# A change to a kernel

A Trainium2 kernel in raw Bass. Each change is traced through the code before it is run; then its result is given, and at the end why.

## The inputs

The reference program's inputs, by name, type and shape:

~~~text
x: float32 [8, 1024, 640]
ctx_2048: float32 [8, 64, 1024]
fside_Bx4x4_0: float32 [8, 4, 4]
L0_xattn_w_q: float32 [640, 640]
L0_xattn_w_k: float32 [1024, 640]
L0_xattn_w_v: float32 [1024, 640]
L0_xattn_w_k_ip: float32 [1024, 640]
L0_xattn_w_v_ip: float32 [1024, 640]
L0_xattn_w_out: float32 [640, 640]
L0_xattn_b_out: float32 [640]
~~~

## The kernel

This version passes the check below. Parts that the changes do not touch are left out, as marked.

~~~python
from contextlib import ExitStack
import concourse.bass as bass
from concourse import mybir
F32 = mybir.dt.float32
F32R = mybir.dt.float32r
ACT = mybir.ActivationFunctionType
ALU = mybir.AluOpType
AX = mybir.AxisListType
P = 128
HEADS, DH = 20, 32
NIP = 8
BOXES = 4
NEG = -10000.0
GRID = 32
GQ = 512
GT = GQ // P
LINE = 64
RING = 4
LOADS = 7
WRING = 5
Q_AHEAD = 2
def attention_kernel(nc, xT_dram, textT, ipT, bbox, w_q, w_k, w_v, w_k_ip, w_v_ip, w_out, b_out, grid_x, grid_y, outT):
    B, D, S = xT_dram.shape
    C, TT = textT.shape
    TI = ipT.shape[1]
    NTEXT = TT // B
    KEYS = NTEXT + NIP
    KD, KC = D // P, C // P
# ... lines 29 to 32 left out
    PAIRS = HEADS // 2
    HP = P // 2
# ... lines 35 to 37 left out
    BLOCKS = -(-TT // P)
    TAIL = TT - (BLOCKS - 1) * P
# ... lines 40 to 43 left out
    v_scratch = nc.dram_tensor("v_scratch", (TT, D), F32).ap()
    v_ip_scratch = nc.dram_tensor("v_ip_scratch", (TI, D), F32).ap()
    whole = ExitStack()
    with whole:
        def sb(name, shape, dt=F32, stack=whole):
            return stack.enter_context(nc.sbuf_tensor(name, shape, dt))
        def sem(name):
            return whole.enter_context(nc.semaphore(name))
# ... lines 52 to 54 left out
        wo_hi, wo_lo = sb("wo_hi", [P, KD, D], F32R), sb("wo_lo", [P, KD, D], F32R)
        xin = sb("xin", [P, 2, KD, GQ])
# ... lines 57 to 61 left out
        bias = sb("bias", [P, LINE])
# ... lines 63 to 66 left out
        x_loaded = [sem("x_loaded0"), sem("x_loaded1")]
        small_loaded, ident_zeroed, ident_made = sem("small_loaded"), sem("ident_zeroed"), sem("ident_made")
        xT_hi_done, xT_lo_done = sem("xT_hi_done"), sem("xT_lo_done")
        q_ready, q_hi_done, q_lo_done = sem("q_ready"), sem("q_hi_done"), sem("q_lo_done")
        k_zeroed, k_raw_loaded, k_hi_built, k_built = (sem(n) for n in ("k_zeroed", "k_raw_loaded", "k_hi_built", "k_built"))
        l_bank = bank[6:8]
        def wait(eng, s, value):
            if not (isinstance(value, int) and value <= 0):
                eng.wait_ge(s, value)
# ... lines 76 to 81 left out
        def x_hi_part(act, g, u, k):
            nc.scalar.activation(x_tile(xT_hi, k), xin[:, u, k, :], ACT.Copy).then_inc(xT_hi_done, 1)
        def x_lo_part(dve, g, u, k):
            dve.wait_ge(xT_hi_done, KD * g + k + 1)
            nc.vector.tensor_tensor(x_tile(xT_lo, k), xin[:, u, k, :], x_tile(xT_hi, k).bitcast(F32), ALU.subtract).then_inc(xT_lo_done, 1)
# ... lines 87 to 94 left out
        def q_hi_part(act, g, m):
            act.wait_ge(q_ready, KD * g + m + 1)
            nc.scalar.activation(qT_hi[:, m, :], l_bank[(m + 1) % 2][:], ACT.Copy).then_inc(q_hi_done, 1)
        def q_lo_part(dve, g, m):
            dve.wait_ge(q_hi_done, KD * g + m + 1)
            nc.vector.tensor_tensor(qT_lo[:, m, :], l_bank[(m + 1) % 2][:], qT_hi[:, m, :].bitcast(F32), ALU.subtract).then_inc(q_lo_done, 1)
        def k_head(t, j):
            return t[j * DH:(j + 1) * DH, :, j, :]
        def k_hi_part(act, b, raw=None):
            if raw is None:
                act.wait_ge(k_raw_loaded, 16 * b)
                raw = k_raw[:]
            for j in range(HPT):
                nc.scalar.activation(k_head(k_hi, j), raw[j * DH:(j + 1) * DH], ACT.Copy).then_inc(k_hi_built, 1)
        def k_lo_part(dve, b, raw=None):
            raw = k_raw[:] if raw is None else raw
            for j in range(HPT):
                dve.wait_ge(k_hi_built, HPT * b + j + 1)
                nc.vector.tensor_tensor(k_head(k_lo, j), raw[j * DH:(j + 1) * DH], k_head(k_hi, j).bitcast(F32), ALU.subtract).then_inc(k_built, 1)
        def load_k(sp, b):
            sp.dma_start(k_raw[:].rearrange("p m k -> p (m k)"), k_scratch[:, b, :]).then_inc(k_raw_loaded, 16)
        s_bank, t_bank, v_bank = bank[0:4], bank[2:4], bank[4:6]
        v_raw_loaded, v_zeroed, v_hi_built, v_built = (sem(n) for n in ("v_raw_loaded", "v_zeroed", "v_hi_built", "v_built"))
        score_ready, pT_ready, pv_ready, out_ready = (sem(n) for n in ("score_ready", "pT_ready", "pv_ready", "out_ready"))
        score_copied, exp_done, res_done, pT_hi_done, pv_moved, oT_hi_done = (
            sem(n) for n in ("score_copied", "exp_done", "res_done", "pT_hi_done", "pv_moved", "oT_hi_done"))
        max_done, sum_done, inv_done, pT_lo_done, pv_added, out_done = (
            sem(n) for n in ("max_done", "sum_done", "inv_done", "pT_lo_done", "pv_added", "out_done"))
        mask_added, max_subbed, prob_done, oT_lo_done = (sem(n) for n in ("mask_added", "max_subbed", "prob_done", "oT_lo_done"))
        last_max_subbed, last_prob_done = sem("last_max_subbed"), sem("last_prob_done")
        stored = [sem("stored0"), sem("stored1")]
        SPANS = ((0, NTEXT), (NTEXT, KEYS))
        def units_for_tile(t):
            return -(-(t + 1) * SW // 512)
        def tile(t):
# ... lines 130 to 132 left out
        def subtract_top(eng, t):
            for n, (k0, k1) in enumerate(SPANS):
                s = tile(t)[:, :, k0:k1]
                ins = eng.tensor_tensor(s, s, top[:, t, n, :].unsqueeze(2).broadcast_to([P, HEADS, k1 - k0]), ALU.subtract)
# ... lines 137 to 142 left out
        def score_unit(pe, g, n, b, new_batch):
            if n < 2:
                wait(pe, score_copied, UNITS * g)
            elif n < 4:
                wait(pe, pT_lo_done, PAIRS * g)
# ... lines 148 to 159 left out
        def copy_scores(act, g, u):
            act.wait_ge(score_ready, UNITS * g + u + 1)
            nc.scalar.activation(prob[:, u * 512:(u + 1) * 512], s_bank[u % 4][:], ACT.Copy).then_inc(score_copied, 1)
# ... lines 163 to 173 left out
        def sums(dve, g, t, n):
            dve.wait_ge(exp_done, GT * g + n + 1)
            for span, (k0, k1) in enumerate(SPANS):
                nc.vector.tensor_reduce(total[:, t, span, :], tile(t)[:, :, k0:k1], AX.X, ALU.add).then_inc(sum_done, 1)
            dve.wait_ge(sum_done, 2 * (GT * g + n + 1))
            nc.vector.reciprocal(inv[:, t, :, :], total[:, t, :, :]).then_inc(inv_done, 1)
        def add_mask(pool, g, t):
# ... lines 181 to 183 left out
            nc.gpsimd.tensor_tensor(ip, ip, m, ALU.add).then_inc(mask_added, 1)
# ... lines 185 to 187 left out
        def normalise(pool, g, t, shared, count):
            pool.wait_ge(inv_done, GT * g + turns(shared).index(t) + 1)
            scale_by_inv(nc.gpsimd, t).then_inc(prob_done, count)
        setup = ExitStack()
        with setup:
            tails = sb("tails", [P, KC, 2, TI], F32R, setup)
            ipT_parts = sb("ipT_parts", [P, KC, 2, TI], F32R, setup)
            w_raw = sb("w_raw", [P, LOADS, D], F32, setup)
            k_ip = sb("k_ip", [TI, D], F32, setup)
# ... lines 197 to 199 left out
            with ExitStack() as context:
                ctxT = sb("ctxT", [P, KC, 2, TT], F32R, context)
            ctxT_hi, ctxT_lo = ctxT[:, :, 0, :], ctxT[:, :, 1, :]
            v_text = sb("v_text", [P, BLOCKS, D], F32, setup)
            v_ip, v_ip_lo, v_tail_lo = (sb(n, [TI, D], F32, setup) for n in ("v_ip", "v_ip_lo", "v_tail_lo"))
            gx, gy = grid[:, 0:1], grid[:, 1:1 + TPB]
            ctx_raw = prob[:, 0:RING * (TT + TI)].rearrange("p (r t) -> p r t", r=RING)
            k_all = prob[:, RING * (TT + TI):RING * (TT + TI) + B * KD * KEYS].rearrange("p (b m k) -> p b m k", b=B, m=KD)
            in_y0 = RING * (TT + TI) + B * KD * KEYS
            inside_y = prob[:, in_y0:in_y0 + 2 * B * BOXES * TPB].rearrange("p (e n t) -> p e n t", e=2, t=TPB)
            any_in = inside_y[:, 1, 0:B, :]
            k_ip_lo = v_raw[0:TI, :]
            w_hi, w_lo = (t[:].rearrange("p m q -> p (m q)").rearrange("p (r d) -> p r d", r=RING) for t in (qT_hi, qT_lo))
            chunks = []
            for k in range(KC):
                chunks += [("k", k), ("k_ip", k)] if k < KC - 1 else [("k_ip", k), ("k", k)]
            chunks += [("q", k) for k in range(KD)]
            for k in range(KC):
                chunks += [("v_ip", k), ("v", k)]
            V0 = chunks.index(("v_ip", 0))
            WO0 = len(chunks)
            chunks += [("out", k) for k in (1, 2, 3, 4, 0)]
            weights = {"v": w_v, "k": w_k, "v_ip": w_v_ip, "k_ip": w_k_ip, "q": w_q, "out": w_out}
            key_chunks = [c for c in chunks if c[0] in ("k", "k_ip")]
            value_chunks = chunks[V0:WO0]
            def split_dst(c):
                name, k = chunks[c]
                if name == "q":
                    return wq_hi[:, k, :], wq_lo[:, k, :]
                if name == "out":
                    return wo_hi[:, k, :], wo_lo[:, k, :]
# ... lines 231 to 243 stand in the diff
            v_text_ready, v_ip_ready = sem("v_text_ready"), sem("v_ip_ready")
            k_text_act, k_text_dve, k_ipT_act = sem("k_text_act"), sem("k_text_dve"), sem("k_ipT_act")
            k_ip_moved, k_ip_added = sem("k_ip_moved"), sem("k_ip_added")
            v_ip_moved, v_ip_added = sem("v_ip_moved"), sem("v_ip_added")
            v_tail_moved, v_text_act, v_text_dve = sem("v_tail_moved"), sem("v_text_act"), sem("v_text_dve")
            mask_step, v_stored, k_stored = sem("mask_step"), sem("v_stored"), sem("k_stored")
            def wait_lo(eng, name, k):
                c = chunks.index((name, k))
                eng.wait_ge(w_lo_done[c % 2], c // 2 + 1)
            K_IP_BANKS = ((5, 0, 512), (6, 512, D))
# ... lines 254 to 258 left out
                    return (b0, 0, 0, WIDE), (b0 + 1, 0, WIDE, D)
                return (b0 + 1, NARROW, 0, NARROW), (b0 + 2, 0, NARROW, D)
            with nc.Block() as block:
                @block.sync
                def _(sp):
                    def load_chunk(c):
                        if c >= LOADS:
                            wait_lo(sp, *chunks[c - LOADS])
                        name, k = chunks[c]
# ... lines 268 to 274 stand in the diff
                        name, k = chunks[c]
                        load_chunk(c)
                        if name == ("k" if k < KC - 1 else "k_ip"):
                            load_ctx(k)
                        if (name, k) == ("k_ip", RING - 1):
                            sp.dma_start(bias[:, 0:KD], b_out).then_inc(small_loaded, 16)
                            sp.dma_start(boxes[:].rearrange("p n f -> p (n f)"),
                                         bbox.rearrange("(o b) m f -> o (b m f)", o=1).broadcast_to([P, B * BOXES * 4])).then_inc(small_loaded, 16)
                            sp.dma_start(gx, grid_x).then_inc(small_loaded, 16)
                            sp.dma_start(gy, grid_y).then_inc(small_loaded, 16)
                        if (name, k) == ("k", KC - 1):
                            sp.dma_start(xin[:, 0, :, :], x_half[0, 0]).then_inc(x_loaded[0], 16)
                    for c in range(V0, V0 + WRING):
                        load_chunk(c)
                    sp.dma_start(xin[:, 1, :, :], x_half[1, 0]).then_inc(x_loaded[1], 16)
                    for c in range(V0 + WRING, len(chunks)):
                        load_chunk(c)
                    sp.wait_ge(v_ip_added, 2)
                    sp.wait_ge(v_text_act, 1)
                    sp.wait_ge(v_text_dve, 1)
                    for h in range(2):
                        sp.dma_start(v_raw[h * KEYS:h * KEYS + NTEXT, :], v_text[0:NTEXT, 0, :]).then_inc(v_raw_loaded, 16)
                        sp.dma_start(v_raw[h * KEYS + NTEXT:(h + 1) * KEYS, :], v_ip[0:NIP, :]).then_inc(v_raw_loaded, 16)
                    sp.dma_start(v_ip_scratch, v_ip[:]).then_inc(v_stored, 16)
                    sp.wait_ge(v_text_act, 2)
                    sp.wait_ge(v_text_dve, 6)
                    sp.dma_start(v_scratch[0:(BLOCKS - 1) * P, :].rearrange("(i p) d -> p i d", p=P), v_text[:, 0:BLOCKS - 1, :]).then_inc(v_stored, 16)
                    sp.dma_start(v_scratch[(BLOCKS - 1) * P:TT, :], v_text[0:TAIL, BLOCKS - 1, :]).then_inc(v_stored, 16)
                    sp.wait_ge(v_raw_loaded, 64)
                    sp.wait_ge(v_stored, 48)
                @block.gpsimd
                def _(pool):
                    def lo_chunk(c):
                        hi, lo = split_dst(c)
                        pool.wait_ge(w_hi_done, c + 1)
                        nc.gpsimd.tensor_tensor(lo, w_raw[:, c % LOADS, :], hi.bitcast(F32), ALU.subtract).then_inc(w_lo_done[1], 1)
# ... lines 311 to 317 left out
                    ahead = [c for c in mine if c < V0 + WRING]
                    behind = [c for c in mine if V0 + WRING <= c < WO0]
                    for c in ahead:
                        lo_chunk(c)
# ... lines 322 to 326 left out
                    lo_chunk(behind[0])
                    sub_max(pool, 0, 2, 1)
                    lo_chunk(behind[1])
                    sub_max(pool, 0, 3, 1)
                    lo_chunk(behind[2])
                    normalise(pool, 0, 0, 0, 1)
                    lo_chunk(behind[3])
                    normalise(pool, 0, 1, 0, 1)
                    for c in behind[4:]:
                        lo_chunk(c)
                    normalise(pool, 0, 2, 0, 1)
                    normalise(pool, 0, 3, 0, 1)
                    for c in mine:
                        if c >= WO0:
                            lo_chunk(c)
                @block.scalar
                def _(act):
                    def round_chunk(c):
                        act.wait_ge(w_loaded[c % LOADS], 16 * (c // LOADS + 1))
# ... lines 346 to 354 stand in the diff
                            if value_chunks[n] == ("v", KC - 1):
                                act.wait_ge(v_text_ready, 3 * BLOCKS // 2)
                            elif value_chunks[n] == ("v_ip", KC - 1):
                                act.wait_ge(v_ip_ready, len(V_IP_BANKS))
                            else:
                                act.wait_ge(value_w_used, n + 1)
                        nc.scalar.activation(split_dst(c)[0], w_raw[:, c % LOADS, :], ACT.Copy).then_inc(w_hi_done, 1)
                    for c in range(V0):
                        name, k = chunks[c]
                        round_chunk(c)
# ... lines 365 to 373 stand in the diff
                            x_hi_part(act, 0, 0, k)
                    for n, (i, c0, c1) in enumerate(K_IP_BANKS):
                        act.wait_ge(k_ip_ready, n + 1)
                        nc.scalar.activation(k_ip_lo[:, c0:c1], bank[i][TI:P, 0:c1 - c0], ACT.Copy).then_inc(k_ip_moved, 1)
                    for m in range(0, KD, 2):
                        act.wait_ge(k_text_ready, m + 1)
                        nc.scalar.activation(k_all[:, :, m, 0:NTEXT], bank[m][:, 0:TT].rearrange("p (b k) -> p b k", b=B),
                                             ACT.Copy, scale=SCALE).then_inc(k_text_act, 1)
                    q_hi_part(act, 0, 0)
                    act.wait_ge(k_ipT_ready, 1)
                    nc.scalar.activation(k_all[:, :, :, NTEXT:KEYS].rearrange("p b m k -> p m b k"),
                                         bank[5][:, 0:KD * TI].rearrange("p (m b k) -> p m b k", b=B, k=NIP), ACT.Copy, scale=SCALE).then_inc(k_ipT_act, 1)
                    act.wait_ge(k_ipT_act, 1)
                    act.wait_ge(k_text_act, (KD + 1) // 2)
                    act.wait_ge(k_text_dve, KD // 2)
                    act.dma_start(k_scratch.rearrange("p b n -> p (b n)"), k_all.rearrange("p b m k -> p (b m k)")).then_inc(k_stored, 16)
                    act.wait_ge(k_zeroed, 2)
                    k_hi_part(act, 0, k_all[:, 0, :, :])
                    for m in range(1, KD):
                        q_hi_part(act, 0, m)
                        round_chunk(V0 + m - 1)
# ... lines 395 to 401 stand in the diff
                    exponentials(act, 0, 0, 0)
                    for n in range(3):
                        round_chunk(c + n)
                    exponentials(act, 0, 1, 0)
                    act.wait_ge(x_loaded[1], 16)
                    for k in range(2):
                        x_hi_part(act, 1, 1, k)
                    for n in range(3, 5):
# ... lines 410 to 418 left out
                    for n, (i, c0, c1) in enumerate(V_IP_BANKS):
                        act.wait_ge(v_ip_ready, n + 1)
                        nc.scalar.activation(v_ip_lo[:, c0:c1], bank[i][TI:P, 0:c1 - c0], ACT.Copy).then_inc(v_ip_moved, 1)
                    for i in range(2):
                        act.wait_ge(v_text_ready, 2 * i + 1)
                        wide, = (p for p in v_pieces(i) if p[3] - p[2] == WIDE)
                        nc.scalar.activation(v_text[:, i, wide[2]:wide[3]], bank[wide[0]][:, wide[1]:wide[1] + WIDE], ACT.Copy).then_inc(v_text_act, 1)
                    act.wait_ge(v_text_ready, 3 * BLOCKS // 2)
                    act.wait_ge(v_text_dve, BLOCKS - 1)
                    for i, at, c0, c1 in v_pieces(BLOCKS - 1):
# ... lines 429 to 434 stand in the diff
                        hi, lo = split_dst(c)
                        dve.wait_ge(w_hi_done, c + 1)
                        nc.vector.tensor_tensor(lo, w_raw[:, c % LOADS, :], hi.bitcast(F32), ALU.subtract).then_inc(w_lo_done[0], 1)
                    def make_mask():
                        steps = [0]
                        def step(ins):
                            ins.then_inc(mask_step, 1)
                            steps[0] += 1
# ... lines 443 to 458 left out
                        for n in range(BOXES):
                            nc.vector.tensor_scalar(mask_b[:, :, :, n], any_in, NEG, None, ALU.mult)
                            last = nc.vector.tensor_scalar(mask_b[:, :, :, BOXES + n], inside[:, :, n, :], 1.0, -NEG, ALU.subtract, ALU.mult)
                        step(last)
                    mine = [c for c in range(len(chunks)) if c % 2 == 0]
                    for c in range(V0):
                        name, k = chunks[c]
                        if c in mine:
                            lo_chunk(c)
# ... lines 468 to 476 stand in the diff
                            x_lo_part(dve, 0, 0, k)
                    for n, (i, c0, c1) in enumerate(K_IP_BANKS):
                        dve.wait_ge(k_ip_moved, n + 1)
                        nc.vector.tensor_tensor(k_ip[:, c0:c1], bank[i][0:TI, 0:c1 - c0], k_ip_lo[:, c0:c1], ALU.add).then_inc(k_ip_added, 1)
                    for m in range(1, KD, 2):
                        dve.wait_ge(k_text_ready, m + 1)
                        nc.vector.tensor_scalar(k_all[:, :, m, 0:NTEXT], bank[m][:, 0:TT].rearrange("p (b k) -> p b k", b=B),
                                                SCALE, None, ALU.mult).then_inc(k_text_dve, 1)
                    q_lo_part(dve, 0, 0)
                    k_lo_part(dve, 0, k_all[:, 0, :, :])
                    ahead = [c for c in mine if V0 <= c < V0 + WRING]
                    behind = [c for c in mine if V0 + WRING <= c < WO0]
                    for m in range(1, KD):
                        q_lo_part(dve, 0, m)
                    for c in ahead:
                        lo_chunk(c)
                    for t in range(GT):
                        maxima(dve, 0, t)
                    lo_chunk(behind[0])
                    sums(dve, 0, 0, 0)
                    lo_chunk(behind[1])
                    sums(dve, 0, 1, 1)
                    for k in range(2):
# ... lines 500 to 509 stand in the diff
                    for c in out_chunks:
                        lo_chunk(c)
                    for n, (i, c0, c1) in enumerate(V_IP_BANKS):
                        dve.wait_ge(v_ip_moved, n + 1)
                        nc.vector.tensor_tensor(v_ip[:, c0:c1], bank[i][0:TI, 0:c1 - c0], v_ip_lo[:, c0:c1], ALU.add).then_inc(v_ip_added, 1)
                    for i in range(BLOCKS - 1):
                        dve.wait_ge(v_text_ready, 2 if i < 2 else 5)
                        for bk, at, c0, c1 in reversed(v_pieces(i)):
                            if c1 - c0 == NARROW or i == BLOCKS - 2:
                                nc.vector.tensor_copy(v_text[:, i, c0:c1], bank[bk][:, at:at + c1 - c0]).then_inc(v_text_dve, 1)
                    for n, (i, at, c0, c1) in enumerate(v_pieces(BLOCKS - 1)):
# ... lines 521 to 526 stand in the diff
                        wait_lo(pe, "k", k)
                        hi, lo = place("k", k)
                        for m in range(KD):
                            rows = slice(m * P, (m + 1) * P)
                            ins = three(bank[m][:, 0:TT], hi[:, rows], lo[:, rows], ctxT_hi[:, k, :], ctxT_lo[:, k, :], k == 0, k == KC - 1)
                            if k == KC - 1:
                                ins.then_inc(k_text_ready, 1)
                        if k < KC - 1:
# ... lines 535 to 540 stand in the diff
                                ins = nc.tensor.matmul(bank[i][:, 0:c1 - c0], toks, w[:, c0:c1], start=k == 0 and part == 0, stop=k == KC - 1 and part == 1)
                            if k == KC - 1:
                                ins.then_inc(ready, 1)
                        if k < KC - 1:
                            ins.then_inc(used, 1)
                    def text_values(k):
                        wait_lo(pe, "v", k)
                        hi, lo = place("v", k)
                        for n in (2, 3, 0, 1) if k < KC - 1 else range(BLOCKS):
                            if k == 0 and n % 2 == 0:
                                pe.wait_ge(score_copied, UNITS if n == 0 else UNITS - 2)
                            for i, at, c0, c1 in v_pieces(n):
                                first = k == 0 and at == 0
                                last = k == KC - 1 and not (n % 2 == 0 and c0 > 0)
                                dst = bank[i][:, at:at + c1 - c0]
                                if n < BLOCKS - 1:
                                    toks = slice(n * P, (n + 1) * P)
                                    ins = three(dst, ctxT_hi[:, k, toks], ctxT_lo[:, k, toks], hi[:, c0:c1], lo[:, c0:c1], first, last)
# ... lines 559 to 564 left out
                        if k < KC - 1:
                            ins.then_inc(value_w_used, 1)
                    for k in range(KC):
                        pe.wait_ge(ctx_lo_done, k + 1)
                        if k < KC - 1:
                            text_keys(k)
                        ip_tokens("k_ip", k, K_IP_BANKS, key_w_used, k_ip_ready)
                    text_keys(KC - 1)
                    for m in range(KD):
# ... lines 574 to 581 left out
                        if m == 0:
                            pe.wait_ge(ident_made, 1)
                            pe.wait_ge(k_ip_added, 2)
                            for n in range(KD):
                                ins = nc.tensor.transpose(bank[5][:, n * TI:(n + 1) * TI], k_ip[:, n * P:(n + 1) * P], ident[0:TI, 0:TI])
# ... lines 587 to 589 left out
                    for k in range(KC):
# ... lines 591 to 599 left out
        res = sb("res", [P, 2, KD, GQ])
# ... lines 601 to 604 left out
        v_parts = sb("v_parts", [P, PAIRS, 2, HP], F32R)
        def own_rows(p):
            return (slice(0, HP), slice(HP, P)) if p % 2 == 0 else (slice(HP, P), slice(0, HP))
        def q_slot(s, ahead=Q_AHEAD):
            rest = KD - ahead
            return [(ahead + i // KD, i % KD) for i in range(s * rest, (s + 1) * rest)]
        def q_finished(s, ahead=Q_AHEAD):
            return [m for m, k in q_slot(s, ahead) if k == KD - 1]
# ... lines 613 to 616 left out
        with nc.Block() as block:
            @block.sync
            def _(sp):
                def load_v(b):
                    sp.wait_ge(v_built, 2 * b)
                    for h in range(2):
                        sp.dma_start(v_raw[h * KEYS:h * KEYS + NTEXT, :], v_scratch.rearrange("(b k) d -> b k d", b=B)[b]).then_inc(v_raw_loaded, 16)
                        sp.dma_start(v_raw[h * KEYS + NTEXT:(h + 1) * KEYS, :], v_ip_scratch.rearrange("(b k) d -> b k d", b=B)[b]).then_inc(v_raw_loaded, 16)
                def group(g, u, b, stores, loads):
                    if loads and u == 0:
                        sp.wait_ge(k_built, HPT * (b + 1))
                        load_k(sp, b + 1)
                    if loads and u == 1:
                        load_v(b + 1)
                    if loads:
                        sp.wait_ge(res_done, KD * (g + 1))
                        sp.wait_ge(xT_lo_done, KD * (g + 1))
                        sp.dma_start(xin[:, u, :, :], x_half[u, b + 1]).then_inc(x_loaded[u], 16)
# ... lines 635 to 637 left out
                def store(g, u, b, m):
                    sp.wait_ge(out_done, KD * g + m + 1)
                    sp.dma_start(out_half[u, b, m], res[:, u, m, :]).then_inc(stored[u], 16)
                group(0, 0, 0, False, True)
                group(1, 1, 0, True, True)
                with sp.Fori(1, B - 1) as b:
# ... lines 644 to 649 left out
                for u in range(2):
                    sp.wait_ge(stored[u], 16 * KD * NG // 2)
            @block.gpsimd
            def _(pool):
                def oT_part(g, m):
                    pool.wait_ge(oT_hi_done, KD * g + m + 1)
                    nc.gpsimd.tensor_tensor(oT_lo[:, m, :], o_raw[:, m % 2, :], oT_hi[:, m, :].bitcast(F32), ALU.subtract).then_inc(oT_lo_done, 1)
                def softmax(g, shared=0):
                    tiles = [(t, 1) for t in range(GT)] if not shared else [(t, 1 + t // (GT - 2)) for t in range(GT - 1)]
                    add_mask(pool, g, 0)
                    oT_part(g - 1, KD - 1)
                    add_mask(pool, g, 1)
                    add_mask(pool, g, 2)
                    for t, count in tiles:
                        sub_max(pool, g, t, count)
                        if t == 0:
# ... lines 666 to 679 stand in the diff
                    group(2 * b + 1)
                group(NG - 2)
                group(NG - 1, 1)
                oT_part(NG - 1, KD - 1)
            @block.scalar
            def _(act):
                def pT_part(g, p):
                    act.wait_ge(pT_ready, PAIRS * g + p + 1)
                    nc.scalar.activation(pT_hi[:, p % 2, :], t_bank[p % 2][:], ACT.Copy).then_inc(pT_hi_done, 1)
                def move_pv(g, p):
                    act.wait_ge(pv_ready, PAIRS * g + p + 1)
                    own, other = own_rows(p)
                    nc.scalar.activation(pv_part[own, :], v_bank[p % 2][other, :], ACT.Copy).then_inc(pv_moved, 1)
                def oT_part(g, m):
                    act.wait_ge(pv_added, PAIRS * g + 2 * m + 2)
                    nc.scalar.activation(oT_hi[:, m, :], o_raw[:, m % 2, :], ACT.Copy).then_inc(oT_hi_done, 1)
                def residual(g, u, b, m):
                    if m == 0:
                        wait(act, x_loaded[u], 16 * (b + 1))
                        wait(act, stored[u], 16 * KD * b)
                    nc.scalar.activation(res[:, u, m, :], xin[:, u, m, :], ACT.Identity, bias=bias[:, m:m + 1]).then_inc(res_done, 1)
                def v_hi_part(b):
                    act.wait_ge(v_zeroed, 1)
                    act.wait_ge(v_raw_loaded, 64 * (b + 1))
                    wait(act, pv_ready, PAIRS * GPB * b)
                    for j in range(2):
                        nc.scalar.activation(v_head(v_parts, 0, j), v_own(j), ACT.Copy).then_inc(v_hi_built, 1)
                def softmax(g, u, b, more, shared=0):
                    def split_x(k0, k1):
                        if more:
                            if k0 == 0:
                                act.wait_ge(x_loaded[1 - u], 16 * (b + u + 1))
# ... lines 712 to 721 left out
                        if n == 0:
                            split_x(3, KD)
                    for m in range(KD):
                        residual(g, u, b, m)
                    if u == 0:
                        v_hi_part(b)
                    elif more:
                        act.wait_ge(score_ready, UNITS * (g + 1))
                        k_hi_part(act, b + 1)
# ... lines 731 to 738 stand in the diff
                            oT_part(g, s - 1)
                        if more:
                            for m in q_finished(s, ahead):
                                q_hi_part(act, g + 1, m)
                        for p in (2 * s, 2 * s + 1):
# ... lines 744 to 756 stand in the diff
                with act.Fori(1, B - 1) as b:
                    group(2 * b, 0, b, True)
                    group(2 * b + 1, 1, b, True)
                group(NG - 2, 0, B - 1, True)
                group(NG - 1, 1, B - 1, False, 1)
                oT_part(NG - 1, KD - 1)
            @block.vector
            def _(dve):
                def pT_part(g, p):
                    dve.wait_ge(pT_hi_done, PAIRS * g + p + 1)
                    nc.vector.tensor_tensor(pT_lo[:, p % 2, :], t_bank[p % 2][:], pT_hi[:, p % 2, :].bitcast(F32), ALU.subtract).then_inc(pT_lo_done, 1)
                def add_pv(g, p):
                    m, own = p // 2, own_rows(p)[0]
                    if p % 2 == 0:
                        wait(dve, oT_lo_done, KD * g + max(m - 1, 0))
                    dve.wait_ge(pv_moved, PAIRS * g + p + 1)
                    nc.vector.tensor_tensor(o_raw[own, m % 2, :], v_bank[p % 2][own, :], pv_part[own, :], ALU.add).then_inc(pv_added, 1)
                def output(g, u, m):
                    if m == 0:
                        dve.wait_ge(res_done, KD * (g + 1))
                    dve.wait_ge(out_ready, KD * g + m + 1)
                    r = res[:, u, m, :]
                    nc.vector.tensor_tensor(r, l_bank[m % 2][:], r, ALU.add).then_inc(out_done, 1)
                def v_lo_part(b):
                    for j in range(2):
                        dve.wait_ge(v_hi_built, 2 * b + j + 1)
                        nc.vector.tensor_tensor(v_head(v_parts, 1, j), v_own(j), v_head(v_parts, 0, j).bitcast(F32), ALU.subtract).then_inc(v_built, 1)
                def softmax(g, u, b, more, shared=0):
                    def split_x(k0, k1):
                        if more:
                            for k in range(k0, k1):
                                x_lo_part(dve, g + 1, 1 - u, k)
                    for t in range(GT):
                        maxima(dve, g, t)
                        if t == 2:
                            split_x(0, 2)
# ... lines 793 to 796 left out
                    for n, t in enumerate(turns(shared)):
# ... lines 798 to 800 left out
                        sums(dve, g, t, n)
                        if shared and n == 3:
                            dve.wait_ge(inv_done, GT * (g + 1) - 1)
                            scale_by_inv(nc.vector, GT - 1).then_inc(last_prob_done, 1)
                        if n not in (1, 2):
                            output(g - 1, 1 - u, n + 1)
                    if u == 0:
                        v_lo_part(b)
                    elif more:
                        k_lo_part(dve, b + 1)
# ... lines 811 to 818 stand in the diff
                            for m in q_finished(s, ahead):
                                q_lo_part(dve, g + 1, m)
                        for p in (2 * s, 2 * s + 1):
                            add_pv(g, p)
                            if p + 2 < PAIRS:
                                pT_part(g, p + 2)
# ... lines 825 to 834 stand in the diff
                    group(2 * b + 1, 1, b, True)
                group(NG - 2, 0, B - 1, True)
                group(NG - 1, 1, B - 1, False, 1)
                for m in range(KD):
                    output(NG - 1, 1, m)
            @block.tensor
            def _(pe):
                def p_transpose(g, p, shared):
# ... lines 843 to 854 left out
                def pv_pair(g, p, b, new_batch):
                    if p == 0 and new_batch:
                        pe.wait_ge(v_built, 2 * (b + 1))
                    wait(pe, pv_added, PAIRS * g + max(p - 1, 0))
                    pe.wait_ge(pT_lo_done, PAIRS * g + p + 1)
                    v = v_parts[:, p, :, :].rearrange("p s c -> p (s c)")
                    nc.tensor.matmul(v_bank[p % 2][:], v, pT_hi[:, p % 2, :], start=True, stop=False)
                    nc.tensor.matmul(v_bank[p % 2][:], v, pT_lo[:, p % 2, :], start=False, stop=True).then_inc(pv_ready, 1)
                def out_tile(g, m, more=True):
                    if m >= 2:
                        pe.wait_ge(out_done, KD * g + m - 1)
                    elif more:
# ... lines 867 to 870 left out
                    for k in range(KD):
                        if m == 0:
                            pe.wait_ge(oT_lo_done, KD * g + k + 1)
                        ins = three(l_bank[m % 2][:], wo_hi[:, k, cols], wo_lo[:, k, cols], oT_hi[:, k, :], oT_lo[:, k, :], k == 0, k == KD - 1)
                    ins.then_inc(out_ready, 1)
                def scores(g, b, new_batch, more):
# ... lines 877 to 880 left out
                    if more:
                        for m in range(Q_AHEAD):
                            wait(pe, out_done, KD * g - (1 if m == 0 else 0))
                            q_steps(pe, g + 1, m)
                def values(g, b, new_batch, more, shared=0, ahead=Q_AHEAD):
                    p_transpose(g, 0, shared)
                    p_transpose(g, 1, shared)
                    for s in range(KD):
                        if more:
                            for m, k in q_slot(s, ahead):
                                if k == 0:
                                    pe.wait_ge(q_lo_done, KD * (g + 1) + m - 1)
                                q_steps(pe, g + 1, m, k, k + 1)
                        for p in (2 * s, 2 * s + 1):
                            pv_pair(g, p, b, new_batch)
                            if p + 2 < PAIRS:
                                p_transpose(g, p + 2, shared)
                def group(g, b, new_batch, more, shared=0):
                    scores(g, b, new_batch, more)
                    values(g, b, new_batch, more, shared)
                values(0, 0, True, True, ahead=3)
# ... lines 902 to 907 left out
                for m in range(KD):
                    out_tile(NG - 1, m, more=False)
# ... lines 910 to 939 left out
~~~

## The check

Each version is built for the chip and then run in the instruction-level simulator with its race detector on. The run must end, and the outputs must be finite and agree with the reference within bounds. A version can fail by a data race, a semaphore race, a deadlock, NaN or inf, wrong values, a read of memory that it has not written, or a refusal by the build. The simulator fills memory that was never written with NaN and refuses most reads of bytes that still belong to an earlier tile.

## Change 1, to the kernel above

~~~diff
--- before.py
+++ after.py
@@ -231,13 +231,16 @@
                 return place(name, k)
             def place(name, k):
                 if name in ("k", "k_ip"):
-                    s = key_chunks.index((name, k)) % RING
-                    return w_hi[:, s, :], w_lo[:, s, :]
+                    s = key_chunks.index((name, k)) % (RING + WRING)
+                    if s < RING:
+                        return w_hi[:, s, :], w_lo[:, s, :]
+                    return wo_hi[:, s - RING, :], wo_lo[:, s - RING, :]
                 s = value_chunks.index((name, k)) % WRING
                 return wo_hi[:, s, :], wo_lo[:, s, :]
             ctx_loaded = [sem(f"ctx_loaded{i}") for i in range(RING)]
             w_loaded = [sem(f"w_loaded{i}") for i in range(LOADS)]
             ctx_hi_done, ctx_lo_done = sem("ctx_hi_done"), sem("ctx_lo_done")
+            toks_hi_done, toks_lo_done = sem("toks_hi_done"), sem("toks_lo_done")
             w_hi_done, key_w_used, value_w_used = sem("w_hi_done"), sem("key_w_used"), sem("value_w_used")
             w_lo_done = [sem("w_lo_done_dve"), sem("w_lo_done_pool")]
             k_text_ready, k_ip_ready, k_ipT_ready = (sem(n) for n in ("k_text_ready", "k_ip_ready", "k_ipT_ready"))
@@ -268,7 +271,7 @@
                         sp.dma_start(w_raw[:, c % LOADS, :], weights[name][k * P:(k + 1) * P, :]).then_inc(w_loaded[c % LOADS], 16)
                     def load_ctx(k):
                         if k >= RING:
-                            sp.wait_ge(ctx_lo_done, k - RING + 1)
+                            sp.wait_ge(toks_lo_done, k - RING + 1)
                         sp.dma_start(ctx_raw[:, k % RING, 0:TT], textT[k * P:(k + 1) * P, :]).then_inc(ctx_loaded[k % RING], 16)
                         sp.dma_start(ctx_raw[:, k % RING, TT:TT + TI], ipT[k * P:(k + 1) * P, :]).then_inc(ctx_loaded[k % RING], 16)
                     for c in range(V0):
@@ -346,9 +349,12 @@
                         name, k = chunks[c]
                         if name in ("k", "k_ip"):
                             n = key_chunks.index((name, k))
-                            wait(act, key_w_used, n - RING + 1)
+                            wait(act, key_w_used, n - RING - WRING + 1)
                         elif name in ("v", "v_ip"):
                             n = value_chunks.index((name, k))
+                            if n == 0:
+                                act.wait_ge(k_ip_ready, len(K_IP_BANKS))
+                                act.wait_ge(k_text_ready, KD)
                             wait(act, value_w_used, n - WRING + 1)
                         elif name == "out":
                             n = max(n for n in range(len(value_chunks)) if n % WRING == k)
@@ -365,9 +371,9 @@
                         if name == ("k" if k < KC - 1 else "k_ip"):
                             raw = ctx_raw[:, k % RING, :]
                             act.wait_ge(ctx_loaded[k % RING], 32 * (k // RING + 1))
-                            nc.scalar.activation(ctxT_hi[:, k, :], raw[:, 0:TT], ACT.Copy)
+                            nc.scalar.activation(ctxT_hi[:, k, :], raw[:, 0:TT], ACT.Copy).then_inc(ctx_hi_done, 1)
                             nc.scalar.activation(tails[:, k, 0, :], raw[:, TT - TAIL:TT], ACT.Copy)
-                            nc.scalar.activation(ipT_parts[:, k, 0, :], raw[:, TT:TT + TI], ACT.Copy).then_inc(ctx_hi_done, 1)
+                            nc.scalar.activation(ipT_parts[:, k, 0, :], raw[:, TT:TT + TI], ACT.Copy).then_inc(toks_hi_done, 1)
                         if name == "q":
                             if k == 0:
                                 act.wait_ge(x_loaded[0], 16)
@@ -395,7 +401,7 @@
                     round_chunk(V0 + WRING - 1)
                     act.wait_ge(k_stored, 16)
                     act.wait_ge(k_built, HPT)
-                    act.wait_ge(ctx_lo_done, KC)
+                    act.wait_ge(toks_lo_done, KC)
                     for u in range(UNITS):
                         copy_scores(act, 0, u)
                     c = V0 + WRING
@@ -429,6 +435,7 @@
                         nc.scalar.activation(v_tail_lo[:, c0:c1], bank[i][TAIL:P, at:at + c1 - c0], ACT.Copy).then_inc(v_tail_moved, 1)
                     q_hi_part(act, 1, 0)
                     round_chunk(WO0 + 4)
+                    q_hi_part(act, 1, 1)
                 @block.vector
                 def _(dve):
                     def lo_chunk(c):
@@ -468,9 +475,10 @@
                         if name == ("k" if k < KC - 1 else "k_ip"):
                             raw = ctx_raw[:, k % RING, :]
                             dve.wait_ge(ctx_hi_done, k + 1)
-                            nc.vector.tensor_tensor(ctxT_lo[:, k, :], raw[:, 0:TT], ctxT_hi[:, k, :].bitcast(F32), ALU.subtract)
+                            nc.vector.tensor_tensor(ctxT_lo[:, k, :], raw[:, 0:TT], ctxT_hi[:, k, :].bitcast(F32), ALU.subtract).then_inc(ctx_lo_done, 1)
+                            dve.wait_ge(toks_hi_done, k + 1)
                             nc.vector.tensor_tensor(tails[:, k, 1, :], raw[:, TT - TAIL:TT], tails[:, k, 0, :].bitcast(F32), ALU.subtract)
-                            nc.vector.tensor_tensor(ipT_parts[:, k, 1, :], raw[:, TT:TT + TI], ipT_parts[:, k, 0, :].bitcast(F32), ALU.subtract).then_inc(ctx_lo_done, 1)
+                            nc.vector.tensor_tensor(ipT_parts[:, k, 1, :], raw[:, TT:TT + TI], ipT_parts[:, k, 0, :].bitcast(F32), ALU.subtract).then_inc(toks_lo_done, 1)
                             if k == KC - 3:
                                 make_mask()
                         if name == "q":
@@ -500,10 +508,10 @@
                         x_lo_part(dve, 1, 1, k)
                     lo_chunk(behind[2])
                     sums(dve, 0, 2, 2)
+                    lo_chunk(behind[3])
+                    sums(dve, 0, 3, 3)
                     for k in range(2, KD):
                         x_lo_part(dve, 1, 1, k)
-                    lo_chunk(behind[3])
-                    sums(dve, 0, 3, 3)
                     for c in behind[4:]:
                         lo_chunk(c)
                     out_chunks = [c for c in mine if c >= WO0]
@@ -521,6 +529,7 @@
                         dve.wait_ge(v_tail_moved, n + 1)
                         nc.vector.tensor_tensor(v_text[0:TAIL, BLOCKS - 1, c0:c1], bank[i][0:TAIL, at:at + c1 - c0], v_tail_lo[:, c0:c1], ALU.add).then_inc(v_text_dve, 1)
                     q_lo_part(dve, 1, 0)
+                    q_lo_part(dve, 1, 1)
                 @block.tensor
                 def _(pe):
                     def text_keys(k):
@@ -535,6 +544,7 @@
                             ins.then_inc(key_w_used, 1)
                     def ip_tokens(name, k, banks, used, ready):
                         wait_lo(pe, name, k)
+                        pe.wait_ge(toks_lo_done, k + 1)
                         toks = ipT_parts[:, k, :, :].rearrange("p s t -> p (s t)")
                         for n, (i, c0, c1) in enumerate(banks):
                             for part, w in enumerate(place(name, k)):
@@ -666,14 +676,22 @@
                             add_mask(pool, g, 3)
                     for t, count in tiles:
                         normalise(pool, g, t, shared, count)
-                def values(g):
+                def first_residual(m):
+                    if m == 0:
+                        pool.wait_ge(x_loaded[0], 16)
+                    nc.gpsimd.tensor_scalar(res[:, 0, m, :], xin[:, 0, m, :], bias[:, m:m + 1], None, ALU.add).then_inc(res_done, 1)
+                def values(g, residuals=False):
                     for m in range(KD - 1):
+                        if residuals:
+                            first_residual(m)
                         oT_part(g, m)
+                    if residuals:
+                        first_residual(KD - 1)
                 def group(g, shared=0):
                     softmax(g, shared)
                     values(g)
-                nc.gpsimd.memset(v_parts[:].rearrange("p n s c -> p (n s c)").bitcast(F32), 0.0).then_inc(v_zeroed, 1)
-                values(0)
+                nc.gpsimd.memset(v_parts[:, :, 0, :].bitcast(F32), 0.0).then_inc(v_zeroed, 1)
+                values(0, True)
                 group(1)
                 with pool.Fori(1, B - 1) as b:
                     group(2 * b)
@@ -731,8 +749,10 @@
                     if more:
                         for m in range(Q_AHEAD):
                             q_hi_part(act, g + 1, m)
-                def values(g, u, b, more, ahead=Q_AHEAD, residuals=False):
+                def values(g, u, b, more, ahead=Q_AHEAD, build=False):
                     pT_part(g, 0)
+                    if build:
+                        v_hi_part(b)
                     pT_part(g, 1)
                     for s in range(KD):
                         if s:
@@ -744,13 +764,9 @@
                             move_pv(g, p)
                             if p + 2 < PAIRS:
                                 pT_part(g, p + 2)
-                        if residuals:
-                            residual(g, u, b, s)
                 def group(g, u, b, more, shared=0):
                     softmax(g, u, b, more, shared)
                     values(g, u, b, more)
-                v_hi_part(0)
-                q_hi_part(act, 1, 1)
                 q_hi_part(act, 1, 2)
                 values(0, 0, 0, True, 3, True)
                 group(1, 1, 0, True)
@@ -811,8 +827,10 @@
                     if more:
                         for m in range(Q_AHEAD):
                             q_lo_part(dve, g + 1, m)
-                def values(g, more, ahead=Q_AHEAD):
+                def values(g, more, ahead=Q_AHEAD, build=False):
                     pT_part(g, 0)
+                    if build:
+                        v_lo_part(0)
                     pT_part(g, 1)
                     for s in range(KD):
                         if more:
@@ -825,10 +843,9 @@
                 def group(g, u, b, more, shared=0):
                     softmax(g, u, b, more, shared)
                     values(g, more)
-                v_lo_part(0)
-                q_lo_part(dve, 1, 1)
+                nc.vector.memset(v_parts[:, :, 1, :].bitcast(F32), 0.0)
                 q_lo_part(dve, 1, 2)
-                values(0, True, 3)
+                values(0, True, 3, True)
                 group(1, 1, 0, True)
                 with dve.Fori(1, B - 1) as b:
                     group(2 * b, 0, b, True)
~~~

### Trace

1. Hunks in order.
- `place`: key chunks rotate over 9 slots, 4 in `w_hi/w_lo` (over `qT_hi/qT_lo`) and 5 in `wo_hi/wo_lo`. New semaphores `toks_hi_done`, `toks_lo_done`.
- `load_ctx` waits on `toks_lo_done`.
- `round_chunk`: the key wait becomes `n - RING - WRING + 1`. The first value chunk waits on `k_ip_ready` and `k_text_ready`.
- Act context split: increments after `ctxT_hi` and after `ipT_parts`.
- Before `copy_scores`: `toks_lo_done`.
- `q_hi_part(act, 1, 1)` moves to the end of setup, as does `q_lo_part(dve, 1, 1)`.
- DVE context split: two increments and a new wait.
- DVE: `lo_chunk(behind[3])` and `sums(0,3,3)` move ahead of three `x_lo_part` calls.
- PE `ip_tokens` waits on `toks_lo_done`.
- Pool: group 0's residuals (`res[:,0]`, `xin[:,0]`, `bias`, `res_done`). Its memset covers only half 0 of `v_parts`.
- Act: no group 0 residuals; `v_hi_part(0)` comes after `pT_part(0,0)`.
- DVE: memset of half 1; `v_lo_part(0)` comes after `pT_part(0,0)`.

2. Key slots. KD = 640/128 = 5, so `wo_hi` has 5 rows and `s - RING` is 0..4. PE increments `key_w_used` once per key chunk in chunk order (k, k_ip), except for the last two. Chunk n=8 waits for 0, which is no wait, and takes slot 8. Chunk n=9 waits for 1, so chunk 0 has been used, and takes slot 0. Chunk n=13 waits for 5, so chunk 4, the first in `wo`, has been used. The last, n=2KC-1, waits for 2KC-9, below the 2KC-2 total. The lo half follows `w_hi_done`, so it inherits the order, on Pool or DVE alike. The count is exact.

3. Can a value chunk overwrite a key chunk in `wo`? The last two key chunks have no `key_w_used`. Act at n=0 waits for `k_ip_ready` 2 and `k_text_ready` 5. PE increments the first on the two bank loops at k=KC-1, and the second on each m of `text_keys(KC-1)`. TensorE matmuls complete in program order, per the Trainium skill's TensorE page, so all key reads are over. Could the new waits block? `round_chunk(V0)` is called in the m=1 trip, after `k_built` work that already needs both. No cycle. The output weights come later, behind `value_w_used`, `v_ip_ready` or `v_text_ready`. The q projection overwrites `qT` after `q_ready`, which follows every key matmul.

4. Context parts. Act writes `ctxT_hi` (+1 `ctx_hi_done`), then `tails`, then `ipT_parts` (+1 `toks_hi_done`). DVE waits for k+1 on the first before `ctxT_lo`, and k+1 on the second before the tail and ip parts. `tails` has no increment of its own; ScalarE is strict FIFO and the next instruction carries the increment. PE's `text_keys(k)` reads only `ctxT`, after `ctx_lo_done`. `ip_tokens` reads `ipT_parts` after `pe.wait_ge(toks_lo_done, k + 1)`. `tails` serves the values, after PE has passed `toks_lo_done` KC. The reload of `ctx_raw` slot k%4 waits for `toks_lo_done` k-3: for k=4 that is 1, the last DVE read of slot 0, itself after act's last read. `copy_scores` overwrites that part of `prob` after KC. All reads are covered.

5. Does the DVE reorder make a cycle? `behind[3]` needs only `w_hi_done`; `sums` needs `exp_done`. In the printed act code nothing waits on `xT_lo_done`. PE's q steps for group 1 need it, with `l_bank` = banks 6, 7. The value pieces take b0..b0+2 per block pair, six banks, and V_IP needs two more, apparently 6 and 7 (the line is left out). So group 1's q steps would follow the values. Moving chunk work earlier can only release `w_raw` slots sooner. No cycle appears.

6. `q_hi_part(act, 1, 1)` in setup: is `q_ready` 7 reached there? PE's second block starts with `values(0, ..., ahead=3)`, which computes m from 3 on, so m=0..2 are issued in setup, in left-out lines. PE's m=2 needs bank 7 back, from q_lo of m=0, which DVE does just before. `qT` row 1 for group 0 was read by scores that PE issued before these q steps. Counts stay in order: group 0's five, then 1,0 and 1,1, then 1,2 in the next block. `q_slot`'s first wait, KD+2 = 7, is met.

7. Pool residuals. Operands are SBUF F32 with a [P,1] F32 scalar, and no PSUM, so they are legal for GpSimd. `x_loaded[0]` ≥ 16 is waited. `bias` was loaded in setup; which setup line waits on `small_loaded` is left out, but the old act residual read it in this block with no wait on it either, so the order must come from setup and the block boundary. `res` is first written here and read by DVE after `res_done` ≥ 5. The arithmetic x+bias is unchanged.

8. Semaphore question: `res_done` now has two incrementing engines. Could act's group 1 residuals meet `res_done >= 5` for Pool's? Act in `softmax(1)`, with u=1, b=0, runs `split_x(0, ..)`, whose wait is `x_loaded[0]` ≥ 16·2 = 32. SP issues that load only after `res_done` ≥ 5, when only Pool's five exist. Residuals follow in act's order. So 1..5 are Pool's and 6..10 act's. SP's load overwrites `xin[:,0]` after Pool's reads, by the same wait.

9. Deadlock from the interleave? Pool: residual 0, oT 0, ... residual 3, oT 3, residual 4. oT 3 needs `oT_hi_done` 4, given by act at s=4 of `values(0)`, before `softmax(1)`. Act's wait for 32 comes later. DVE `output(0,0,0)` is in group 1. Progress holds.

10. `v_parts`. Half 0: Pool memset → `v_zeroed` 1 → act `v_hi_part` → `v_hi_built` → DVE → `v_built` 2 → PE. Half 1: `nc.vector.memset(v_parts[:, :, 1, :]...)` has no increment, and DVE later writes part of it in `v_lo_part(0)`. Is that write over a write ordered? Both are on VectorE, a strict FIFO, with `q_lo_part(1,2)` and `pT_part(0,0)` between. The Trainium skill's same-engine warning concerns a read after a write; nothing on DVE reads the memset's bytes, as `v_lo_part` reads half 0 and `v_raw`. PE sees zeros after `v_built` from the same queue. Strided 3-D F32 memset is legal. The two memsets cover all of the buffer, 2·64 columns per pair. How the detector treats an unwaited same-engine write after write is the remaining doubt; the skill does not say.

11. Order of the build: PE issues transposes 0 and 1 before `pv_pair`. Act does pT hi 0, then v_hi (`v_raw_loaded` 64, met in setup), then pT hi 1. DVE does pT lo 0, v_lo, pT lo 1. PE's `pv_pair(0,0)` waits for `v_built` 2. Nothing in v_hi waits on PE, since its `pv_ready` value is 0. No cycle.

12. Weighing: slots, counts and moved waits close. The riskiest new access is the DVE memset under `v_lo_part(0)`, closed by queue order and by `v_built`; next is the shared `res_done`, closed by `x_loaded[0]` ≥ 32. The forecast is a pass, with a data race as the residual risk.

Verdict before the run: it passes the check (chance of passing: 77 in 100).

### Result

The version failed with a data race.

~~~text
RaceCondition: Single-core race (core 0)
WRITE(v_parts) without proper synchronization with prior op WRITE(v_parts) which is DVE instruction #115, but this WRITE is only synchronized with DVE instructions through #114.
Prior Instruction I-2601 : DVE Memset out=[dt.float32@v_parts_set+64:[[1280, 128], [128, 10], [1, 64]]] mode=Const constant=0 
Current Instruction I-2607 : DVE TensorTensor wait:S[v_hi_built]>=1 out=[dt.float32r@v_parts_set+64:[[1280, 64], [128, 10], [1, 32]]] in=[dt.float32@v_raw_set:[[640, 64], [64, 10], [1, 32]], dt.float32@v_parts_set:[[1280, 64], [128, 10], [1, 32]]] op=AluOpType.subtract  update:S[v_built]++1
~~~

## Trying a fix

I-2601 is the change's DVE memset of half 1 of `v_parts`, DVE instruction #115. I-2607 is the first subtract of `v_lo_part(0)`, whose output overlaps that half. It waits only for `v_hi_built` 1, which comes from act after Pool's `v_zeroed`; neither includes #115, so the order reaches only #114. Step 10 named this pair but took queue order for enough. The added memset line, without an increment, set the fault off: one Pool memset formerly covered both halves and reached DVE through `v_zeroed` and `v_hi_built`. The repair must give the memset a completion count that DVE awaits before either subtract. A semaphore of its own leaves the count of `v_zeroed` alone. Pool's half already has its wait, and no other printed line repeats the slip.

~~~diff
--- before.py
+++ after.py
@@ -123,4 +123,5 @@
         mask_added, max_subbed, prob_done, oT_lo_done = (sem(n) for n in ("mask_added", "max_subbed", "prob_done", "oT_lo_done"))
         last_max_subbed, last_prob_done = sem("last_max_subbed"), sem("last_prob_done")
+        v_lo_zeroed = sem("v_lo_zeroed")
         stored = [sem("stored0"), sem("stored1")]
         SPANS = ((0, NTEXT), (NTEXT, KEYS))
@@ -831,4 +832,5 @@
                     pT_part(g, 0)
                     if build:
+                        dve.wait_ge(v_lo_zeroed, 1)
                         v_lo_part(0)
                     pT_part(g, 1)
@@ -844,5 +846,5 @@
                     softmax(g, u, b, more, shared)
                     values(g, more)
-                nc.vector.memset(v_parts[:, :, 1, :].bitcast(F32), 0.0)
+                nc.vector.memset(v_parts[:, :, 1, :].bitcast(F32), 0.0).then_inc(v_lo_zeroed, 1)
                 q_lo_part(dve, 1, 2)
                 values(0, True, 3, True)
~~~

The wait for `v_lo_zeroed` 1 puts the memset's completion before both subtracts, and `v_built` carries it on to PE. The memset waits on nothing later, so no cycle appears, and one increment meets one wait. One more semaphore is the only resource. The remaining risk is a fault hidden behind this one, such as the shared `res_done`; there SP's wait for 5 precedes act's increments through `x_loaded[0]` 32, so a pass is likely. Chance of passing: 88 in 100.

The patched version passed the check.

The run confirms that the patch cures the fault for the check; the patched version was not run on a chip. It keeps the split of the memset and costs one semaphore and one wait. "The repair must give the memset a completion count that DVE awaits" is too narrow: a count on `v_zeroed`, awaited at 2 by act, would also reach DVE through `v_hi_built`.

## Why change 1 failed

The deciding rule comes from the message: for the race detector, DVE queue order alone does not order two overlapping DVE writes. Before the change, act's wait on `v_zeroed` stood for all of `v_parts`. A chip is probably unharmed: by the Trainium skill's VectorE page, one intervening DVE op removed even the measured stale read, and here `q_lo_part(dve, 1, 2)` and `pT_part(0, 0)` intervene.

On a chip. Only the checker objects to this; by the code and the pages no harm to the result on a chip follows (not run).

The trace in hindsight. Step 10 found the exact pair, then closed it with "Both are on VectorE, a strict FIFO", which took issue order for completion order. It left the detector as "the remaining doubt". The printed code held a sign, though for a read after a write: `sums` waits on its own engine's `sum_done` before `reciprocal`. Listing what each wait ahead of `v_lo_part(0)` reports would have shown that none covers the memset.

Step 4's use of queue order for `tails` is a different case: DVE waits on the later Act increment, so a semaphore crosses over. Step 12 repeats step 10's error by naming "queue order" as the closing line. `v_built` is no help there, since the flagged write itself makes that increment.

Step 3's "after `k_built` work" is loose: Act has there run `k_hi_part` but not yet waited on `k_built`. Its conclusion holds, because Act's own earlier waits already reach `k_ip_ready` 2 and `k_text_ready` 5. The `res_done` of step 8 stays shared in the patched version, which passed.

To carry over. When an initialising memset moves onto the engine that later overwrites part of the same buffer, check that the memset, or a later compute instruction of its queue, increments a semaphore and that some wait before the overwrite reports that increment, directly or through another engine, or that an explicit drain stands between the two. Queue order on VectorE does not satisfy this race detector, and the old zeroing semaphore may now cover only another part of the buffer.
